# A change to a kernel

A Trainium2 kernel in raw Bass for eight cores. Each change is traced through the code before it is run; then its result is given, and at the end why.

## The inputs

From the reference program:

~~~python
kernel_name = 'mk_seq_preln_d1_jaxref_1024_be196f'
def setup_inputs(seed: int = 0):
    np.random.seed(seed)
    _w = jnp.asarray
    def _L0_attn_setup():
        import jax, jax.numpy as jnp
        import numpy as np
        B, T, E = (2, 2048, 1024)
        H, DH = (16, 64)
        DKV = 256
        DR = 32
        def _rope(x):
            d = x.shape[-1]
            t = x.shape[-2]
            half = d // 2
            inv = 1.0 / 10000.0 ** (jnp.arange(half, dtype=jnp.float32) / half)
            ang = jnp.arange(t, dtype=jnp.float32)[:, None] * inv[None, :]
            cos, sin = (jnp.cos(ang), jnp.sin(ang))
            x1, x2 = (x[..., :half], x[..., half:])
            return jnp.concatenate([x1 * cos - x2 * sin, x2 * cos + x1 * sin], axis=-1)
        key = jax.random.key(seed)
        ks = jax.random.split(key, 9)
        s = 0.02
        return {'x': jax.random.normal(ks[0], (B, T, E), dtype=jnp.float32), 'Wq': jax.random.normal(ks[1], (E, H * DH), dtype=jnp.float32) * s, 'Wqr': jax.random.normal(ks[2], (E, H * DR), dtype=jnp.float32) * s, 'Wkr': jax.random.normal(ks[3], (E, DR), dtype=jnp.float32) * s, 'Wkvd': jax.random.normal(ks[4], (E, DKV), dtype=jnp.float32) * s, 'Wku': jax.random.normal(ks[5], (DKV, H * DH), dtype=jnp.float32) * s, 'Wvu': jax.random.normal(ks[6], (DKV, H * DH), dtype=jnp.float32) * s, 'Wo': jax.random.normal(ks[7], (E, E), dtype=jnp.float32) * s, 'lobo_log': jnp.zeros((H,), dtype=jnp.float32)}
    _L0_attn_in = _L0_attn_setup()
    def _L0_ffn_setup():
        import jax, jax.numpy as jnp
        import numpy as np
        HIDDEN = 1024
        INNER = 4096
        def _weight_quant(w):
            scale = 1.0 / jnp.clip(jnp.mean(jnp.abs(w)), 1e-05)
            wq = jnp.clip(jnp.round(w * scale), -1.0, 1.0) / scale
            return w + jax.lax.stop_gradient(wq - w)
        def _act_quant(x):
            scale = 127.0 / jnp.clip(jnp.max(jnp.abs(x), axis=-1, keepdims=True), 1e-05)
            xq = jnp.clip(jnp.round(x * scale), -128.0, 127.0) / scale
            return x + jax.lax.stop_gradient(xq - x)
        def _bitlinear(x, w):
            return jnp.einsum('bsi,oi->bso', _act_quant(x), _weight_quant(w))
        key = jax.random.key(seed)
        k0, k1, k2, k3 = jax.random.split(key, 4)
        x = jax.random.normal(k0, (4, 2048, HIDDEN), dtype=jnp.float32)
        w_gate = jax.random.normal(k1, (INNER, HIDDEN), dtype=jnp.float32) / np.sqrt(HIDDEN)
        w_up = jax.random.normal(k2, (INNER, HIDDEN), dtype=jnp.float32) / np.sqrt(HIDDEN)
        w_down = jax.random.normal(k3, (HIDDEN, INNER), dtype=jnp.float32) / np.sqrt(INNER)
        return {'x': x, 'w_gate': w_gate, 'w_up': w_up, 'w_down': w_down}
    _L0_ffn_in = _L0_ffn_setup()
    _d = {
        "L0_attn_x": _L0_attn_in["x"],
        "L0_attn_Wq": _L0_attn_in["Wq"],
        "L0_attn_Wqr": _L0_attn_in["Wqr"],
        "L0_attn_Wkr": _L0_attn_in["Wkr"],
        "L0_attn_Wkvd": _L0_attn_in["Wkvd"],
        "L0_attn_Wku": _L0_attn_in["Wku"],
        "L0_attn_Wvu": _L0_attn_in["Wvu"],
        "L0_attn_Wo": _L0_attn_in["Wo"],
        "L0_attn_lobo_log": _L0_attn_in["lobo_log"],
        "L0_ffn_w_gate": _L0_ffn_in["w_gate"],
        "L0_ffn_w_up": _L0_ffn_in["w_up"],
        "L0_ffn_w_down": _L0_ffn_in["w_down"],
    }
    _x0 = _d["L0_attn_x"]
    _d["L0_attn_x"] = jax.random.normal(jax.random.fold_in(jax.random.key(seed), 1), (16, 2048, 1024), dtype=_x0.dtype)
    del _x0
    return _d
~~~

## The kernel

This version passes the check below. Parts that the changes do not touch are left out, as marked.

~~~python
import math
from contextlib import ExitStack
import numpy as np
import ml_dtypes
import concourse.bass as bass
import concourse.mybir as mybir
from concourse.bass_utils import run_bass_kernel_spmd
# ... lines 8 to 13 stand in the diff
NCORE = 8
SEQ = 2
T = 2048
E = 1024
H, DH, DR, DKV = 16, 64, 32, 256
INNER = 4096
NST = 16
NTILE = SEQ * NST
NPAIR = H // 2
# ... lines 23 to 25 left out
MAGIC = 1.5 * 2.0 ** 23
def host_constants():
# ... lines 28 to 35 left out
    ang = np.arange(T, dtype=np.float64)[None, :] * inv[:, None]
    cos = np.concatenate([np.cos(ang), np.cos(ang)], axis=0)
    sin = np.concatenate([-np.sin(ang), np.sin(ang)], axis=0)
    c["c_tabq"] = np.concatenate(
        [np.full((DH, T), SCALE), cos * SCALE, sin * SCALE],
        axis=0).astype(np.float32)
    c["c_tabk"] = np.concatenate(
        [np.tile(cos, (4, 1)), np.tile(sin, (4, 1))],
        axis=1).astype(np.float32)
    return c
def build_program():
# ... lines 47 to 50 left out
    def din(name, shape, dtype):
        d[name] = nc.dram_tensor(name, shape, dtype, kind="ExternalInput").ap()
    def dscr(name, shape, dtype):
        return nc.dram_tensor(name, shape, dtype, kind="Internal").ap()
# ... lines 55 to 62 left out
    din("wgT", [E, INNER], F32)
    din("wuT", [E, INNER], F32)
    din("wdT", [INNER, E], F32)
# ... lines 66 to 68 left out
    din("c_tabq", [128, T], F32)
    din("c_tabk", [128, 2 * T], F32)
    out_d = nc.dram_tensor("out", [SEQ, T, E], F32, kind="ExternalOutput").ap()
    attnT_scr = dscr("attnT_scr", [SEQ, NPAIR, 128, T], BF16)
    w8_scr = dscr("w8_scr", [3, 128, 32768], FP8)
    wo_scr = dscr("wo_scr", [128, 8 * E], BF16)
    def sb(name, shape, dtype, scope=ctx):
        return scope.enter_context(nc.sbuf_tensor(name, shape, dtype))
    def pst(name, shape, dtype, scope=ctx):
        return scope.enter_context(nc.psum_tensor(name, shape, dtype))
    def sem(name):
        return ctx.enter_context(nc.semaphore(name))
    def sems(name, n):
        return [sem("%s%d" % (name, b)) for b in range(n)]
    def need(eng, s, n):
        if n > 0:
            eng.wait_ge(s, n)
    class Own:
        def __init__(self, name):
            self.s = sem(name)
            self.n = 0
        def count(self, inst):
            self.n += 1
            return inst.then_inc(self.s, 1)
        def settle(self, eng):
            if self.n:
                eng.wait_ge(self.s, self.n)
    vown = Own("vector_done")
    gown = Own("gpsimd_done")
    c_ident = sb("sb_c_ident", [128, 128], BF16)
    c_mask = sb("sb_c_mask", [128, 128], BF16)
    c_onesf = sb("sb_c_onesf", [128, 128], F32)
# ... lines 101 to 107 stand in the diff
    const_in = sem("const_in")
    lobo_exp = sem("lobo_exp")
    with nc.Block() as blk:
        @blk.sync
        def _(sync):
            for name, buf in (("c_ident", c_ident), ("c_mask", c_mask),
                              ("c_onesf", c_onesf), ("lobo4", lb4)):
                sync.dma_start(out=buf[:], in_=d[name]).then_inc(const_in, 16)
            sync.wait_ge(const_in, 16 * 4)
        @blk.scalar
        def _(scalar):
            scalar.wait_ge(const_in, 16 * 4)
            scalar.activation(out=c4[:], in_=lb4[:],
                              func=AF.Exp).then_inc(lobo_exp, 1)
        @blk.vector
        def _(vector):
            vown.count(vector.memset(epsc[:], EPS))
    att = ExitStack()
    hT = sb("hT", [128, 8 * T], BF16, att)
    V = sb("V", [128, NST * E], BF16, att)
    latT = sb("latT", [128, 2 * T], BF16, att)
# ... lines 129 to 132 left out
    wq32 = sb("wq32", [128, 8 * 256], F32, att)
    wqb = [sb("wqb%d" % b, [128, 8 * 256], BF16, att) for b in range(2)]
    QT = [[sb("QT%d%d" % (b, h), [128, T], BF16, att) for h in range(2)]
          for b in range(2)]
    KT = [[sb("KT%d%d" % (b, h), [128, T], BF16, att) for h in range(2)]
          for b in range(2)]
    tabq = sb("tabq", [128, T], F32, att)
    S = pst("S", [128, 4096], F32, att)
    hT3 = hT[:].rearrange("p (k t) -> p k t", k=8)
    latT3 = latT[:].rearrange("p (k t) -> p k t", k=2)
    a_x_in, a_st, a_std, a_h = (sems("a_x_in", 3), sem("a_stats"),
                                sem("a_std"), sem("a_h"))
    a_hT = sems("a_hT", 2)
    a_w_in, a_w = sems("a_w_in", 6), sem("a_w_bf16")
    a_wo_in, a_wo, a_wo_out = sems("a_wo_in", 2), sem("a_wo"), sems(
        "a_wo_out", 2)
    a_tab, a_kr_out = sem("a_tab_in"), sem("a_kr_out")
    a_lat_ps, a_lat = sem("a_lat_ps"), sem("a_lat")
    a_kr_ps, a_kr, a_krd = sem("a_kr_ps"), sem("a_kr_read"), sem("a_kr_done")
    a_v_ps, a_v = sem("a_v_ps"), sem("a_v")
    q_ps, q_ev = sem("q_ps"), sem("q_evicted")
    k_ps, k_ev = sem("k_ps"), sem("k_evicted")
    wq_in, wq_bf = sem("wq_in"), sem("wq_bf16")
    w_row, w_sum, w_mean = sem("w_row"), sem("w_sum"), sem("w_mean")
    def q_matmuls(tensor, ps, P, hd, c):
        for k in range(8):
            a = 256 * k + 128 * hd
            mm = tensor.matmul(
# ... lines 161 to 164 left out
    def k_matmuls(tensor, ps, p, hd, c):
        for k in range(2):
            a = E * k + 64 * (2 * p + hd)
            mm = tensor.matmul(
# ... lines 169 to 172 left out
    def q_evict(vector, ps, P, hd, c):
        vector.tensor_tensor(QT[P % 2][hd][:, 512 * c:512 * (c + 1)],
                             ps[:, 0:512], tabq[:, 512 * c:512 * (c + 1)],
                             ALU.mult).then_inc(q_ev, 1)
# ... lines 177 to 179 left out
    def load_wq(sync, P):
        p = P % NPAIR
        sync.dma_start(
            out=wq32[:].rearrange("p (k n) -> p k n", k=8),
            in_=d["wqp"].rearrange("(k p) n -> p k n", p=128)[
                :, :, 256 * p:256 * (p + 1)]).then_inc(wq_in, 16)
    def stage_prologue(s):
        sc = ExitStack()
# ... lines 188 to 202 left out
        with nc.Block() as blk:
            @blk.sync
            def _(sync):
# ... lines 206 to 227 left out
                for i in range(NST):
# ... lines 229 to 236 left out
                    if i == 4:
                        sync.wait_ge(wq_bf, P0 + 1)
# ... lines 239 to 256 left out
            def _(gpsimd):
                if s == 0:
                    for b, (src, dst) in enumerate(
# ... lines 260 to 262 left out
                        gpsimd.tensor_copy(out=dst[:],
                                           in_=src[:]).then_inc(a_w, 1)
                for x in range(2):
                    gpsimd.wait_ge(wq_in, 16 * (P0 + x + 1))
                    gpsimd.tensor_copy(out=wqb[x][:],
                                       in_=wq32[:]).then_inc(wq_bf, 1)
# ... lines 269 to 276 left out
            def _(vector):
# ... lines 278 to 292 left out
                def hidden(i):
# ... lines 294 to 299 left out
                    vector.tensor_scalar(
                        out=hb[i % 2][:], in0=xb[i % 3][:],
                        scalar1=mv[:, 2 * i:2 * i + 1],
                        scalar2=rs[:, i:i + 1], op0=ALU.subtract,
                        op1=ALU.mult).then_inc(a_h, 1)
                def rope(c):
# ... lines 306 to 309 left out
                    vown.count(vector.tensor_tensor(
                        kra[64:128, :], S[64:128, 1024:1536],
                        tabk[64:128, 512 * c:512 * (c + 1)], ALU.mult))
                    vector.tensor_tensor(
                        krb[64:128, :], S[64:128, 1536:2048],
                        tabk[64:128, T + 512 * c:T + 512 * (c + 1)],
                        ALU.mult).then_inc(a_kr, 1)
                    vown.settle(vector)
                    vector.wait_ge(a_kr, g + 1)
                    vector.tensor_tensor(
                        KT[0][0][64:128, 512 * c:512 * (c + 1)],
                        kra[64:128, :], krb[64:128, :],
                        ALU.add).then_inc(a_krd, 1)
                    vector.wait_ge(a_krd, g + 1)
                    for b, h in ((0, 1), (1, 0), (1, 1)):
                        vown.count(vector.tensor_copy(
# ... lines 326 to 328 left out
                for i in range(1, NST):
# ... lines 330 to 332 left out
                        rope(i // 4 - 2)
                hidden(NST - 1)
                for c in (2, 3):
                    rope(c)
                if s == 0:
                    vector.wait_ge(a_tab, 16)
                for m in range(8):
                    c, hd = divmod(m, 2)
# ... lines 341 to 351 stand in the diff
                        scalar1=1.0 / (INNER * E), scalar2=EPS, op0=ALU.mult,
                        op1=ALU.max))
                    vown.settle(vector)
                    vector.reciprocal(sw[:, 0:3], mw[:, 0:3]).then_inc(
                        w_mean, 1)
            @blk.scalar
            def _(scalar):
                def roots(c):
                    for i in range(4 * c, 4 * c + 4):
                        scalar.wait_ge(a_st, NST * s + i + 1)
# ... lines 362 to 365 left out
                def evict(c):
                    g = 4 * s + c
                    scalar.wait_ge(a_lat_ps, g + 1)
                    scalar.copy(
                        out=latT3[:, :, 512 * c:512 * (c + 1)],
                        in_=S[:, 0:1024].rearrange("p (k t) -> p k t", k=2)
                    ).then_inc(a_lat, 1)
                    for i in range(4 * c, 4 * c + 4):
                        scalar.wait_ge(a_v_ps, NST * s + i + 1)
                        scalar.copy(out=V[:, E * i:E * (i + 1)],
                                    in_=S[:, 2048:3072]).then_inc(a_v, 1)
# ... lines 377 to 386 left out
                for m in range(8):
                    c, hd = divmod(m, 2)
# ... lines 389 to 391 left out
            def _(tensor):
                for c in range(4):
# ... lines 394 to 399 left out
                    for m in range(2):
                        for k in range(8):
                            mm = tensor.matmul(
# ... lines 403 to 408 left out
                    mm.then_inc(a_lat_ps, 1)
                    need(tensor, a_kr, g)
                    for m in range(2):
                        for k in range(8):
                            mm = tensor.matmul(
# ... lines 414 to 417 left out
                                rhs=hT[:, T * k + 512 * c:
                                       T * k + 512 * (c + 1)],
                                start=(k == 0), stop=(k == 7))
                    mm.then_inc(a_kr_ps, 1)
                    tensor.wait_ge(a_lat, g + 1)
                    for i in range(4 * c, 4 * c + 4):
                        need(tensor, a_v, NST * s + i)
                        for k in range(2):
                            for n in range(2):
                                mm = tensor.matmul(
                                    out=S[:, 2048 + 512 * n:
                                          2048 + 512 * (n + 1)],
                                    lhsT=latT[:, T * k + 128 * i:
                                              T * k + 128 * i + 128],
# ... lines 432 to 434 left out
                        mm.then_inc(a_v_ps, 1)
                tensor.wait_ge(wq_bf, P0 + 1)
                for m in range(8):
                    c, hd = divmod(m, 2)
                    need(tensor, k_ev, 8 * P0 + m)
                    k_matmuls(tensor, S[:, 3072:3584], 0, hd,
                              c).then_inc(k_ps, 1)
                    need(tensor, q_ev, 8 * P0 + m)
                    q_matmuls(tensor, S[:, 3584:4096], P0, hd, c).then_inc(
                        q_ps, 1)
                if s == 1:
                    tensor.wait_ge(w_row, 3)
                    tensor.matmul(out=S[:, 0:3], lhsT=c_onesf[:],
                                  rhs=prow[:, 0:3], start=True,
                                  stop=True).then_inc(w_sum, 1)
        sc.close()
    NG = 64
    class Unit:
        pass
# ... lines 454 to 461 stand in the diff
            if Gl < NG:
# ... lines 463 to 469 stand in the diff
                    npiece += 1
                    u.pieces.append((ring, col, min(1024, u.ki - col),
                                     hold[ring], npiece))
                    hold[ring] = (("exp", npiece),)
# ... lines 474 to 488 stand in the diff
    pv_ps = sem("pv_ps")
# ... lines 490 to 591 stand in the diff
                    for b in range(3):
                        sync.wait_ge(t_out[b], 16 * 32)
            @blk.tensor
            def _(tensor):
                def hold_for(waits):
                    for name, n in waits:
                        tensor.wait_ge(released[name], n)
                def scores(u):
                    q = QT[u.P % 2][u.hd]
                    kt = KT[u.P % 2][u.hd]
                    for slot, col, w, waits, k in u.pieces:
                        hold_for(waits)
                        o = 1024 * slot
                        for b in range(0, w, 512):
                            ww = min(512, w - b)
                            end = col + b + ww == u.ki
                            mm = tensor.matmul(
                                out=S[:, o + b:o + b + ww],
                                lhsT=q[:, 128 * u.i:128 * u.i + 128],
                                rhs=kt[:, col + b:col + b + ww],
                                start=True, stop=not end)
                        if end:
                            mm = tensor.matmul(
                                out=S[:, o + w - 128:o + w], lhsT=c_ident[:],
                                rhs=c_mask[:], start=False, stop=True)
# ... lines 617 to 634 stand in the diff
                        for part, src in enumerate((hi, lo)):
                            mm = tensor.matmul(
                                out=S[:, o + 128 * r:o + 128 * r + 128],
                                lhsT=src[Gl % 2][:, 128 * r:128 * r + 128],
# ... lines 639 to 645 stand in the diff
                            u = unit(Gl, n4)
                            if u.n == 0:
# ... lines 648 to 654 stand in the diff
                            slot, waits = kq_slot[m]
                            tensor.wait_ge(wq_bf, P + 1)
                            hold_for(waits)
                            o = 1024 * slot
                            k_matmuls(tensor, S[:, o:o + 512], P % NPAIR, hd,
# ... lines 660 to 746 stand in the diff
                            u = unit(Gl, n4)
                            U = 32 * u.P + u.n
                            scalar.wait_ge(s_nm, U + 1)
# ... lines 750 to 803 stand in the diff
                        h3 = hi[b][:].rearrange("p (u c) -> p u c", u=4)
                        l3 = lo[b][:].rearrange("p (u c) -> p u c", u=4)
                        gown.count(gpsimd.tensor_copy(out=h3, in_=rb))
# ... lines 807 to 832 stand in the diff
        stage_attention(s)
    att.close()
    ffn = ExitStack()
    f_w_in, f_wo_in = sems("f_w_in", 12), sem("f_wo_in")
    f_at_in, f_x_in = sems("f_at_in", 2), sems("f_x_in", 2)
    f_o_ps, f_x2, f_h2 = sem("f_o_ps"), sem("f_x2"), sem("f_h2")
    f_xq, f_xqT = sem("f_xq"), sems("f_xqT", 2)
    f_g_ps, f_u_ps, f_d_ps = sem("f_g_ps"), sem("f_u_ps"), sem("f_d_ps")
    f_gate, f_gup, f_q, f_gT = (sem("f_gate"), sem("f_gup"), sem("f_gupq"),
                                sem("f_gT"))
    f_o, f_out = sem("f_o"), sems("f_out", 2)
    f_var, f_std = sem("f_var"), sem("f_std")
# ... lines 845 to 869 left out
    with nc.Block() as blk:
# ... lines 871 to 932 left out
        def _(tensor):
            def project(t):
                tensor.wait_ge(f_at_in[t % 2], 16 * (t // 2 + 1))
                need(tensor, f_x2, t)
                for k in range(8):
                    for n in range(2):
                        mm = tensor.matmul(
# ... lines 940 to 943 left out
                mm.then_inc(f_o_ps, 1)
            tensor.wait_ge(f_wo_in, 16)
            project(0)
            for t in range(NTILE + 1):
                if t < NTILE:
                    tensor.wait_ge(f_xqT[t % 2], 16 * (t // 2 + 1))
                    for Q in range(4):
                        u = 4 * t + Q
                        for x, ps, wsb, free, done in (
# ... lines 953 to 957 left out
                            for k in range(8):
                                for n in range(2):
                                    a = INNER * k + 1024 * Q + 512 * n
                                    mm = tensor.matmul(
# ... lines 962 to 966 left out
                            mm.then_inc(done, 1)
                        if Q == 1 and t + 1 < NTILE:
                            project(t + 1)
                if t > 0:
# ... lines 971 to 975 left out
                    for k in range(32):
                        for n in range(2):
                            a = E * k + 512 * n
                            mm = tensor.matmul(
# ... lines 980 to 983 left out
                    mm.then_inc(f_d_ps, 1)
# ... lines 985 to 1003 left out
        def _(vector):
            def hidden(t):
# ... lines 1006 to 1008 left out
                vector.tensor_tensor(x2t[:], psO[:], xb[t % 2][:],
                                     ALU.add).then_inc(f_x2, 1)
# ... lines 1011 to 1048 left out
                vector.tensor_scalar(
                    out=xq[:], in0=h2[:], scalar1=MAGIC, scalar2=None,
                    op0=ALU.subtract).then_inc(f_xq, 1)
            def product(t, Q):
# ... lines 1053 to 1057 left out
                vector.tensor_tensor(gup[:, q4], psU[:], gates[u % 2][:],
                                     ALU.mult).then_inc(f_gup, 1)
# ... lines 1060 to 1063 left out
            def rounding(t):
# ... lines 1065 to 1082 left out
                for Q in range(4):
# ... lines 1084 to 1088 left out
                    vector.tensor_scalar(
                        out=gupq[:, q4], in0=gup[:, q4], scalar1=MAGIC,
                        scalar2=None, op0=ALU.subtract).then_inc(f_q, 1)
            def output(t):
# ... lines 1093 to 1095 left out
                vector.scalar_tensor_tensor(
                    out=osb[t % 2][:], in0=psD[:], scalar=fd[:, t:t + 1],
                    in1=x2[t % 3][:], op0=ALU.mult, op1=ALU.add).then_inc(
# ... lines 1099 to 1150 left out
~~~

## The check

Each version is built for the chip and then run in the instruction-level simulator with its race detector on. The run must end, and the outputs must be finite and agree with the reference within bounds. A version can fail by a data race, a semaphore race, a deadlock, NaN or inf, wrong values, a read of memory that it has not written, or a refusal by the build. The simulator fills memory that was never written with NaN and refuses most reads of bytes that still belong to an earlier tile.

## Change 1, to the kernel above

~~~diff
--- before.py
+++ after.py
@@ -8,6 +8,7 @@
 F32 = mybir.dt.float32
 BF16 = mybir.dt.bfloat16
 FP8 = mybir.dt.float8e4
+U32 = mybir.dt.uint32
 AF = mybir.ActivationFunctionType
 ALU = mybir.AluOpType
 AX = mybir.AxisListType
@@ -101,7 +102,6 @@
     c4 = sb("c4", [128, 32], F32)
     lb4 = sb("lb4", [128, 32], F32)
     epsc = sb("epsc", [128, 1], F32)
-    accb = sb("accb", [128, 48], F32)
     prow = sb("prow", [128, 4], F32)
     mw = sb("mw", [128, 4], F32)
     sw = sb("sw", [128, 4], F32)
@@ -341,11 +341,6 @@
                     vector.wait_ge(q_ps, 8 * P0 + m + 1)
                     q_evict(vector, S[:, 3584:4096], P0, hd, c)
                 if s == 1:
-                    for wi in range(3):
-                        vector.tensor_reduce(
-                            out=prow[:, wi:wi + 1],
-                            in_=accb[:, 16 * wi:16 * wi + 16], axis=AX.X,
-                            op=ALU.add).then_inc(w_row, 1)
                     vector.wait_ge(w_sum, 1)
                     vown.count(vector.tensor_scalar(
                         out=mw[:, 0:3], in0=S[:, 0:3],
@@ -454,8 +449,8 @@
     units, kq_slot, pv_slot = [], {}, {}
     ring = 0
     npiece = 0
-    for Gg in range(SEQ * NG + SEQ):
-        sq, Gl = divmod(Gg, NG + 1)
+    for Gg in range(SEQ * (NG + 2)):
+        sq, Gl = divmod(Gg, NG + 2)
         if Gl == 0:
             hold = [(), (), (), ()]
         for n4 in range(4):
@@ -463,7 +458,8 @@
                 u = Unit()
                 u.P = NPAIR * sq + Gl // 8
                 u.n = 4 * (Gl % 8) + n4
-                u.i, u.hd = u.n // 2, u.n % 2
+                u.hd, u.r = n4 // 2, 1 - n4 % 2
+                u.i = 15 - Gl % 8 if u.r else Gl % 8
                 u.ki = 128 * (u.i + 1)
                 u.pieces = []
                 for col in range(0, u.ki, 1024):
@@ -474,15 +470,15 @@
                     ring = (ring + 1) % 4
                 u.last = npiece
                 units.append(u)
-            if n4 == 1 and Gl < NG - 8:
+            if n4 == 1 and Gl >= 2:
+                g = NG * sq + Gl - 2
+                pv_slot[g] = (ring, hold[ring])
+                hold[ring] = (("at", g + 1),)
+                ring = (ring + 1) % 4
+            if n4 == 3 and Gl < NG - 8:
                 m = 8 * (NPAIR * sq + Gl // 8 + 1) + Gl % 8
                 kq_slot[m] = (ring, hold[ring])
                 hold[ring] = (("q", m + 1), ("k", m + 1))
-                ring = (ring + 1) % 4
-            if n4 == 3 and Gl >= 1:
-                g = NG * sq + Gl - 1
-                pv_slot[g] = (ring, hold[ring])
-                hold[ring] = (("at", g + 1),)
                 ring = (ring + 1) % 4
     s_ps, s_nm, s_exp = sem("scores_ps"), sem("s_negmax"), sem("s_exp")
     p_T = sems("p_transposed", 4)
@@ -490,102 +486,91 @@
     d_sum, d_rec, d_hl = sem("den_sum"), sem("den_rec"), sem("den_hilo")
     r_ps, r_sb = sem("r_ps"), sem("r_sb")
     at_sb, at_out = sem("at_sb"), sems("at_out", 2)
-    w_in, w_abs = sems("w_abs_in", 2), sem("w_abs")
+    w_in, w_pos, w_abs = sems("w_abs_in", 4), sem("w_pos"), sem("w_abs")
     t_in, t_c, t_q, t_out = (sems("t_in", 4), sem("t_c"), sem("t_q"),
                              sems("t_out", 3))
     released = {"exp": s_exp, "q": q_ev, "k": k_ev, "at": at_sb}
     def weight_piece(c):
-        wi, k = divmod(c, 16)
-        w3 = d[("wgT", "wuT", "wdT")[wi]].rearrange("(k p) n -> p k n", p=128)
-        if wi == 2:
-            return w3[:, 2 * k:2 * k + 2, :]
-        return w3[:, k // 2:k // 2 + 1, 2048 * (k % 2):2048 * (k % 2 + 1)]
-    def ternary_count(Gl):
-        return (0, 1, 1, 1, 2, 2, 2, 3)[Gl % 8] if Gl < NG else 0
+        wi, a = divmod(c, 32)
+        w = d[("wgT", "wuT", "wdT")[wi]]
+        k, off = divmod(1024 * a, w.shape[1])
+        return w.rearrange("(k p) n -> p k n", p=128)[:, k, off:off + 1024]
+    def pieces_of(Gl):
+        a = 3 * (Gl // 2) + Gl % 2
+        return range(a, a + 1 + Gl % 2) if 0 <= Gl < NG else range(0)
     def stage_attention(s):
         sc = ExitStack()
-        Pb = [sb("P%d_%d" % (s, b), [128, T], BF16, sc) for b in range(4)]
-        PT = [[sb("PT%d_%d%d" % (s, b, h), [128, NST * 256], BF16, sc)
+        Pb = [sb("P%d_%d" % (s, b), [128, 1024 if b % 2 else T], BF16, sc)
+              for b in range(4)]
+        PT = [[sb("PT%d_%d%d" % (s, b, h), [128, 24 * 128], BF16, sc)
                for h in range(2)] for b in range(2)]
-        PT4 = [[PT[b][h][:].rearrange("p (r j q) -> p r j q", r=2, q=128)
-                for h in range(2)] for b in range(2)]
         nm = sb("nm%d" % s, [128, 8], F32, sc)
         nmt = sb("nmt%d" % s, [128, 4], F32, sc)
-        den = [sb("den%d_%d" % (s, b), [128, 8], F32, sc) for b in range(2)]
+        den = [sb("den%d_%d" % (s, b), [128, 6], F32, sc) for b in range(2)]
         dsum = [sb("dsum%d_%d" % (s, b), [128, 4], F32, sc) for b in range(2)]
         rec = [sb("rec%d_%d" % (s, b), [128, 4], F32, sc) for b in range(2)]
         hi = [sb("hi%d_%d" % (s, b), [128, 256], BF16, sc) for b in range(2)]
         lo = [sb("lo%d_%d" % (s, b), [128, 256], BF16, sc) for b in range(2)]
         Rs = sb("Rs%d" % s, [128, 256], F32, sc)
         atb = [sb("atb%d_%d" % (s, b), [128, 256], BF16, sc) for b in range(2)]
+        wr = [sb("wr%d_%d" % (s, b), [128, 1024], F32, sc) for b in range(4)]
         if s == 0:
-            wst = [sb("wst%d" % b, [128, 2048], F32, sc) for b in range(2)]
+            acc = sb("wacc", [128, 1024], F32, sc)
         else:
-            wr = [sb("wr%d" % b, [128, 1024], F32, sc) for b in range(4)]
             w8 = [sb("w8o%d" % b, [128, 1024], FP8, sc) for b in range(3)]
         def unit(Gl, n4):
             return units[32 * NPAIR * s + 4 * Gl + n4]
         with nc.Block() as blk:
             @blk.sync
             def _(sync):
-                stat = 0
-                tl = ts = 0
+                def load_weights(Gl):
+                    for c in pieces_of(Gl):
+                        if s == 0:
+                            need(sync, w_abs, c - 3)
+                        else:
+                            need(sync, t_q, c - 3)
+                        sync.dma_start(
+                            out=wr[c % 4][:], in_=weight_piece(c)).then_inc(
+                                (w_in if s == 0 else t_in)[c % 4], 16)
+                load_weights(0)
                 for Gl in range(NG + 2):
                     Gg = NG * s + Gl
                     for n4 in range(4):
                         if Gl < NG:
                             u = unit(Gl, n4)
                             sync.wait_ge(s_exp, u.last)
-                            if n4 < 2:
+                            if n4 == 0:
                                 need(sync, pv_ps, Gg - 1)
-                            r = n4 // 2
+                            o = 1024 * u.r
                             sync.dma_start_transpose(
-                                out=PT4[Gl % 2][u.hd][:, r, 0:u.i + 1, :],
+                                out=PT[Gl % 2][u.hd][:, o:o + u.ki].rearrange(
+                                    "p (j q) -> p j q", q=128),
                                 in_=Pb[n4][:, 0:u.ki]).then_inc(p_T[n4], 16)
                         if n4 == 0 and Gl % 8 == 1 and Gl < NG - 16:
                             P = NPAIR * s + Gl // 8 + 2
                             sync.wait_ge(wq_bf, P)
                             load_wq(sync, P)
-                        if n4 == 1 and Gl >= 2:
+                        if n4 == 2 and Gl >= 2:
                             p, g = divmod(Gl - 2, 8)
                             sync.wait_ge(at_sb, Gg - 1)
                             sync.dma_start(
-                                out=attnT_scr[s, p, :,
-                                              256 * g:256 * (g + 1)],
-                                in_=atb[Gl % 2][:]).then_inc(
-                                    at_out[Gl % 2], 16)
-                        if s == 0 and n4 == 3 and Gl < NG and Gl % 8 >= 2:
-                            need(sync, w_abs, stat - 1)
-                            sync.dma_start(
-                                out=wst[stat % 2][:].rearrange(
-                                    "p (k n) -> p k n",
-                                    k=(2 if stat >= 32 else 1)),
-                                in_=weight_piece(stat)).then_inc(
-                                    w_in[stat % 2], 16)
-                            stat += 1
-                        if s == 1 and n4 == 0:
-                            for x in range(ternary_count(Gl)):
-                                wi, a = divmod(tl, 32)
-                                src = d[("wgT", "wuT", "wdT")[wi]]
-                                k0, off = divmod(1024 * a, src.shape[1])
-                                need(sync, t_q, tl - 3)
-                                sync.dma_start(
-                                    out=wr[tl % 4][:],
-                                    in_=src.rearrange(
-                                        "(k p) n -> p k n", p=128)[
-                                            :, k0, off:off + 1024]).then_inc(
-                                                t_in[tl % 4], 16)
-                                tl += 1
-                        if s == 1 and n4 == 3 and Gl >= 1:
-                            for x in range(ternary_count(Gl - 1)):
-                                wi, a = divmod(ts, 32)
-                                sync.wait_ge(t_q, ts + 1)
+                                out=attnT_scr[s, p].rearrange(
+                                    "p (i q) -> p i q", q=128)[
+                                        :, g:16 - g:15 - 2 * g, :],
+                                in_=atb[Gl % 2][:].rearrange(
+                                    "p (r q) -> p r q", r=2)).then_inc(
+                                        at_out[Gl % 2], 16)
+                        if n4 == 2:
+                            load_weights(Gl + 1)
+                        if s == 1 and n4 == 3:
+                            for c in pieces_of(Gl - 1):
+                                wi, a = divmod(c, 32)
+                                sync.wait_ge(t_q, c + 1)
                                 sync.dma_start(
                                     out=w8_scr[wi, :, 1024 * a:
                                                1024 * (a + 1)],
-                                    in_=w8[ts % 3][:]).then_inc(
-                                        t_out[ts % 3], 16)
-                                ts += 1
+                                    in_=w8[c % 3][:]).then_inc(
+                                        t_out[c % 3], 16)
                 for b in range(2):
                     sync.wait_ge(at_out[b], 16 * (NG // 2) * (s + 1))
                 if s == 1:
@@ -617,18 +602,28 @@
                         mm.then_inc(s_ps, 1)
                 def pv(Gl, o):
                     p, g = divmod(Gl, 8)
-                    J = 2 * g + 2
-                    for j in range(J):
-                        r0 = 1 if j == J - 1 else 0
+                    for j in range(16 - g):
                         for hd in range(2):
                             a = E * j + 64 * (2 * p + hd)
-                            mm = tensor.matmul(
-                                out=S[64 * hd:64 * hd + 64,
-                                      o + 128 * r0:o + 256].rearrange(
-                                          "p (r q) -> p r q", q=128),
-                                lhsT=V[:, a:a + 64],
-                                rhs=PT4[Gl % 2][hd][:, r0:2, j, :],
-                                start=(j == 0), stop=(j == J - 1))
+                            pt = PT[Gl % 2][hd]
+                            if j <= g:
+                                mm = tensor.matmul(
+                                    out=S[64 * hd:64 * hd + 64,
+                                          o:o + 256].rearrange(
+                                              "p (r q) -> p r q", q=128),
+                                    lhsT=V[:, a:a + 64],
+                                    rhs=pt[:, 0:2048].rearrange(
+                                        "p (r j q) -> p r j q", r=2,
+                                        q=128)[:, :, j, :],
+                                    start=(j == 0), stop=False)
+                            else:
+                                mm = tensor.matmul(
+                                    out=S[64 * hd:64 * hd + 64,
+                                          o + 128:o + 256],
+                                    lhsT=V[:, a:a + 64],
+                                    rhs=pt[:, 1024 + 128 * j:
+                                           1152 + 128 * j],
+                                    start=False, stop=(j == 15 - g))
                     mm.then_inc(pv_ps, 1)
                 def reciprocals(Gl, o):
                     for r in range(2):
@@ -639,7 +634,7 @@
                                 rhs=c_ident[:], start=(part == 0),
                                 stop=(part == 1))
                     mm.then_inc(r_ps, 1)
-                for Gl in range(NG + 1):
+                for Gl in range(NG + 2):
                     Gg = NG * s + Gl
                     for n4 in range(4):
                         if Gl < NG:
@@ -648,7 +643,15 @@
                                 tensor.wait_ge(q_ev, 8 * (u.P + 1))
                                 tensor.wait_ge(k_ev, 8 * (u.P + 1))
                             scores(u)
-                        if n4 == 1 and Gl < NG - 8:
+                        if n4 == 1 and Gl >= 2:
+                            slot, waits = pv_slot[Gg - 2]
+                            hold_for(waits)
+                            tensor.wait_ge(d_hl, Gg - 1)
+                            reciprocals(Gl - 2, 1024 * slot + 512)
+                            for b in range(4):
+                                tensor.wait_ge(p_T[b], 16 * (Gg - 1))
+                            pv(Gl - 2, 1024 * slot)
+                        if n4 == 3 and Gl < NG - 8:
                             P = NPAIR * s + Gl // 8 + 1
                             m = 8 * P + Gl % 8
                             c, hd = divmod(Gl % 8, 2)
@@ -660,87 +663,94 @@
                                       c).then_inc(k_ps, 1)
                             q_matmuls(tensor, S[:, o + 512:o + 1024], P, hd,
                                       c).then_inc(q_ps, 1)
-                        if n4 == 3 and Gl >= 1:
-                            slot, waits = pv_slot[Gg - 1]
-                            for b in range(4):
-                                tensor.wait_ge(p_T[b], 16 * Gg)
-                            hold_for(waits)
-                            pv(Gl - 1, 1024 * slot)
-                            tensor.wait_ge(d_hl, Gg)
-                            reciprocals(Gl - 1, 1024 * slot + 512)
             @blk.vector
             def _(vector):
-                tq = 0
+                def maximum(u):
+                    U = 32 * u.P + u.n
+                    col = nm[:, U % 8:U % 8 + 1]
+                    if len(u.pieces) == 1:
+                        o = 1024 * u.pieces[0][0]
+                        vector.wait_ge(s_ps, u.last)
+                        vector.tensor_reduce(
+                            out=col, in_=S[:, o:o + u.ki], axis=AX.X,
+                            op=ALU.max, negate=True).then_inc(s_nm, 1)
+                        return
+                    h = 2 * u.hd
+                    need(vector, s_nm, U - 1)
+                    for x, (slot, c0, w, waits, k) in enumerate(u.pieces):
+                        o = 1024 * slot
+                        vector.wait_ge(s_ps, k)
+                        vown.count(vector.tensor_reduce(
+                            out=nmt[:, h + x:h + x + 1], in_=S[:, o:o + w],
+                            axis=AX.X, op=ALU.max, negate=True))
+                    vown.settle(vector)
+                    vector.tensor_tensor(col, nmt[:, h:h + 1],
+                                         nmt[:, h + 1:h + 2],
+                                         ALU.min).then_inc(s_nm, 1)
+                def magnitude(c):
+                    w = wr[c % 4][:].bitcast(U32)
+                    vector.wait_ge(w_in[c % 4], 16 * (c // 4 + 1))
+                    vector.tensor_scalar(
+                        out=w, in0=w, scalar1=0x7fffffff, scalar2=None,
+                        op0=ALU.bitwise_and).then_inc(w_pos, 1)
+                def ternary(c):
+                    vector.wait_ge(t_c, c + 1)
+                    need(vector, t_out[c % 3], 16 * (c // 3))
+                    vector.tensor_scalar(
+                        out=w8[c % 3][:], in0=wr[c % 4][:], scalar1=-1.0,
+                        scalar2=None, op0=ALU.max,
+                        saturate=False).then_inc(t_q, 1)
                 for Gl in range(NG + 2):
                     Gg = NG * s + Gl
                     for n4 in range(4):
                         if Gl < NG:
-                            u = unit(Gl, n4)
-                            U = 32 * u.P + u.n
-                            col = nm[:, U % 8:U % 8 + 1]
-                            if len(u.pieces) == 1:
-                                o = 1024 * u.pieces[0][0]
-                                vector.wait_ge(s_ps, u.last)
-                                vector.tensor_reduce(
-                                    out=col, in_=S[:, o:o + u.ki], axis=AX.X,
-                                    op=ALU.max, negate=True).then_inc(s_nm, 1)
-                            else:
-                                h = 2 * (U % 2)
-                                need(vector, s_nm, U - 1)
-                                for x, (slot, c0, w, waits, k) in enumerate(
-                                        u.pieces):
-                                    o = 1024 * slot
-                                    vector.wait_ge(s_ps, k)
-                                    vown.count(vector.tensor_reduce(
-                                        out=nmt[:, h + x:h + x + 1],
-                                        in_=S[:, o:o + w],
-                                        axis=AX.X, op=ALU.max, negate=True))
-                                vown.settle(vector)
-                                vector.tensor_tensor(
-                                    col, nmt[:, h:h + 1],
-                                    nmt[:, h + 1:h + 2],
-                                    ALU.min).then_inc(s_nm, 1)
-                        if n4 == 0 and Gl >= 2:
+                            maximum(unit(Gl, n4))
+                        if n4 == 1 and Gl >= 2:
                             b = Gl % 2
                             o = 1024 * pv_slot[Gg - 2][0]
                             vector.wait_ge(r_sb, Gg - 1)
+                            vector.wait_ge(pv_ps, Gg - 1)
                             need(vector, at_out[b], 16 * ((Gg - 2) // 2))
                             vector.tensor_tensor(
                                 atb[b][:], S[:, o:o + 256], Rs[:],
                                 ALU.mult).then_inc(at_sb, 1)
-                        if n4 == 1 and Gl < NG - 8:
+                        if n4 == 1 and 1 <= Gl <= NG:
+                            b = (Gl - 1) % 2
+                            vector.wait_ge(d_sum, Gg)
+                            vector.reciprocal(rec[b][:],
+                                              dsum[b][:]).then_inc(d_rec, 1)
+                        if n4 % 2 == 1:
+                            x = n4 // 2
+                            if s == 0:
+                                for c in pieces_of(Gl)[x:x + 1]:
+                                    magnitude(c)
+                            else:
+                                for c in pieces_of(Gl - 1)[x:x + 1]:
+                                    ternary(c)
+                        if s == 0 and n4 == 3 and Gl in (22, 43, 64):
+                            wi = Gl // 21 - 1
+                            vector.wait_ge(w_abs, 32 * (wi + 1))
+                            vector.tensor_reduce(
+                                out=prow[:, wi:wi + 1], in_=acc[:], axis=AX.X,
+                                op=ALU.add).then_inc(w_row, 1)
+                        if n4 == 3 and Gl < NG - 8:
                             P = NPAIR * s + Gl // 8 + 1
                             m = 8 * P + Gl % 8
                             c, hd = divmod(Gl % 8, 2)
                             o = 1024 * kq_slot[m][0] + 512
                             vector.wait_ge(q_ps, m + 1)
                             q_evict(vector, S[:, o:o + 512], P, hd, c)
-                        if n4 == 1 and 1 <= Gl <= NG:
-                            b = (Gl - 1) % 2
-                            vector.wait_ge(d_sum, Gg)
-                            vector.reciprocal(rec[b][:],
-                                              dsum[b][:]).then_inc(d_rec, 1)
-                        if s == 1 and n4 == 2 and Gl >= 1:
-                            for x in range(ternary_count(Gl - 1)):
-                                vector.wait_ge(t_c, tq + 1)
-                                need(vector, t_out[tq % 3], 16 * (tq // 3))
-                                vector.tensor_scalar(
-                                    out=w8[tq % 3][:], in0=wr[tq % 4][:],
-                                    scalar1=-1.0, scalar2=None, op0=ALU.max,
-                                    saturate=False).then_inc(t_q, 1)
-                                tq += 1
             @blk.scalar
             def _(scalar):
-                stat = 0
                 if s == 0:
                     scalar.wait_ge(lobo_exp, 1)
-                for Gl in range(NG + 1):
+                for Gl in range(NG + 2):
                     Gg = NG * s + Gl
                     for n4 in range(4):
-                        if n4 == 3 and Gl >= 1:
-                            o = 1024 * pv_slot[Gg - 1][0] + 512
-                            scalar.wait_ge(r_ps, Gg)
-                            need(scalar, at_sb, Gg - 1)
+                        if n4 == 0 and Gl >= 2:
+                            o = 1024 * pv_slot[Gg - 2][0] + 512
+                            scalar.wait_ge(r_ps, Gg - 1)
+                            need(scalar, at_sb, Gg - 2)
                             scalar.copy(out=Rs[:],
                                         in_=S[:, o:o + 256]).then_inc(r_sb, 1)
                         if Gl < NG:
@@ -750,54 +760,75 @@
                             need(scalar, p_T[n4], 16 * (U // 4))
                             for x, (slot, c0, w, waits, k) in enumerate(
                                     u.pieces):
+                                a = 4 + u.hd if x else 2 * u.r + u.hd
                                 scalar.activation(
                                     out=Pb[n4][:, c0:c0 + w],
                                     in_=S[:, 1024 * slot:1024 * slot + w],
                                     func=AF.Exp,
                                     bias=nm[:, U % 8:U % 8 + 1],
-                                    accum_out=den[Gl % 2][
-                                        :, 4 * x + n4:4 * x + n4 + 1]
+                                    accum_out=den[Gl % 2][:, a:a + 1]
                                 ).then_inc(s_exp, 1)
-                        if n4 == 1 and Gl < NG - 8:
+                        if n4 == 3 and Gl < NG - 8:
                             P = NPAIR * s + Gl // 8 + 1
                             m = 8 * P + Gl % 8
                             c, hd = divmod(Gl % 8, 2)
                             o = 1024 * kq_slot[m][0]
                             scalar.wait_ge(k_ps, m + 1)
                             k_evict(scalar, S[:, o:o + 512], P, hd, c)
-                        if s == 0 and n4 == 3 and Gl >= 1 \
-                                and (Gl - 1) % 8 >= 2:
-                            scalar.wait_ge(w_in[stat % 2],
-                                           16 * (stat // 2 + 1))
-                            scalar.activation(
-                                out=wst[stat % 2][:], in_=wst[stat % 2][:],
-                                func=AF.Abs,
-                                accum_out=accb[:, stat:stat + 1]).then_inc(
-                                    w_abs, 1)
-                            stat += 1
             @blk.gpsimd
             def _(gpsimd):
-                tq = 0
                 if s == 1:
                     gpsimd.wait_ge(w_mean, 1)
+                def sum_of_magnitudes(c):
+                    wi, a = divmod(c, 32)
+                    w = wr[c % 4]
+                    gpsimd.wait_ge(w_pos, c + 1)
+                    if a == 0:
+                        need(gpsimd, w_row, wi)
+                        gpsimd.tensor_copy(out=acc[:],
+                                           in_=w[:]).then_inc(w_abs, 1)
+                        return
+                    gpsimd.wait_ge(w_abs, c)
+                    gpsimd.tensor_tensor(acc[:], acc[:], w[:],
+                                         ALU.add).then_inc(w_abs, 1)
+                def rounded(c):
+                    wi = c // 32
+                    w = wr[c % 4]
+                    gpsimd.wait_ge(t_in[c % 4], 16 * (c // 4 + 1))
+                    gown.count(gpsimd.tensor_scalar(
+                        out=w[:], in0=w[:], scalar1=sw[:, wi:wi + 1],
+                        scalar2=MAGIC, op0=ALU.mult, op1=ALU.add))
+                    gown.settle(gpsimd)
+                    gpsimd.tensor_scalar(
+                        out=w[:], in0=w[:], scalar1=MAGIC, scalar2=1.0,
+                        op0=ALU.subtract, op1=ALU.min).then_inc(t_c, 1)
                 for Gl in range(NG + 1):
                     Gg = NG * s + Gl
+                    b = (Gl - 1) % 2
                     if Gl >= 1:
-                        b = (Gl - 1) % 2
-                        p, g = divmod(Gl - 1, 8)
-                        u = unit(Gl - 1, 3)
-                        gpsimd.wait_ge(s_exp, u.last)
+                        p = (Gl - 1) // 8
+                        gpsimd.wait_ge(s_exp, unit(Gl - 1, 3).last)
                         need(gpsimd, d_rec, Gg - 2)
-                        if g >= 4:
-                            gown.count(gpsimd.tensor_tensor(
-                                dsum[b][:], den[b][:, 0:4], den[b][:, 4:8],
-                                ALU.add))
-                            gown.settle(gpsimd)
+                        gown.count(gpsimd.tensor_tensor(
+                            dsum[b][:], den[b][:, 0:4],
+                            c4[:, 4 * p:4 * p + 4], ALU.add))
+                        gown.settle(gpsimd)
                         gpsimd.tensor_tensor(
-                            dsum[b][:],
-                            dsum[b][:] if g >= 4 else den[b][:, 0:4],
-                            c4[:, 4 * p:4 * p + 4], ALU.add).then_inc(
-                                d_sum, 1)
+                            dsum[b][:, 2:4], dsum[b][:, 2:4], den[b][:, 4:6],
+                            ALU.add).then_inc(d_sum, 1)
+                    if Gl % 8 == 2 and Gl < NG - 16:
+                        P = NPAIR * s + Gl // 8 + 2
+                        gpsimd.wait_ge(wq_in, 16 * (P + 1))
+                        need(gpsimd, q_ps, 8 * (P - 1))
+                        gpsimd.tensor_copy(out=wqb[P % 2][:],
+                                           in_=wq32[:]).then_inc(wq_bf, 1)
+                    if s == 0:
+                        for c in pieces_of(Gl - 1):
+                            sum_of_magnitudes(c)
+                    else:
+                        for c in pieces_of(Gl):
+                            rounded(c)
+                    if Gl >= 1:
                         gpsimd.wait_ge(d_rec, Gg)
                         need(gpsimd, r_ps, Gg - 2)
                         rb = rec[b][:].unsqueeze(2).to_broadcast([128, 4, 64])
@@ -807,26 +838,6 @@
                         gown.settle(gpsimd)
                         gpsimd.tensor_tensor(l3, rb, h3,
                                              ALU.subtract).then_inc(d_hl, 1)
-                    if Gl % 8 == 2 and Gl < NG - 16:
-                        P = NPAIR * s + Gl // 8 + 2
-                        gpsimd.wait_ge(wq_in, 16 * (P + 1))
-                        need(gpsimd, q_ps, 8 * (P - 1))
-                        gpsimd.tensor_copy(out=wqb[P % 2][:],
-                                           in_=wq32[:]).then_inc(wq_bf, 1)
-                    if s == 1:
-                        for x in range(ternary_count(Gl)):
-                            wi = tq // 32
-                            w = wr[tq % 4]
-                            gpsimd.wait_ge(t_in[tq % 4], 16 * (tq // 4 + 1))
-                            gown.count(gpsimd.tensor_scalar(
-                                out=w[:], in0=w[:], scalar1=sw[:, wi:wi + 1],
-                                scalar2=MAGIC, op0=ALU.mult, op1=ALU.add))
-                            gown.settle(gpsimd)
-                            gpsimd.tensor_scalar(
-                                out=w[:], in0=w[:], scalar1=MAGIC,
-                                scalar2=1.0, op0=ALU.subtract,
-                                op1=ALU.min).then_inc(t_c, 1)
-                            tq += 1
         sc.close()
     for s in range(SEQ):
         stage_prologue(s)
~~~

### Trace

1. Hunks in order.
 - `U32` is added, and `accb` with its three prologue reductions is removed.
 - The ring plan changes: `NG + 2` groups per sequence, units remapped to `u.hd, u.r`, pv planned at n4=1 two groups late, kq moved to n4=3.
 - `w_in` gets four semaphores and `w_pos` is new. `weight_piece` and `pieces_of` serve both sequences.
 - `Pb` (odd ones 1024 wide), `PT` (3072 columns) and `den` (6 columns) shrink. `wr` exists in both sequences, `wacc` in s=0.
 - Sync, tensor, vector, scalar and gpsimd streams are reordered accordingly. The Abs pass moves from scalar to vector plus gpsimd.

2. Unit shapes. n4=0 and 2 have r=1, i=15-g, so ki = 2048 (g=0) down to 1152 (g=7): always two pieces. n4=1 and 3 have r=0, ki = 128..1024: one piece, which fits the 1024-wide odd `Pb`. Each group has 6 pieces. The den column is `4 + u.hd if x else 2 * u.r + u.hd`: 2,4 / 0 / 3,5 / 1, all six written. Column 2r+hd keeps hd in its low bit, as the old n4 = 2r+hd did, so `c4[:, 4 * p:4 * p + 4]` and the r slices of hi/lo still match.

3. PT. r=0 fills 0..ki≤1024 and r=1 fills 1024..1024+ki≤3072. pv for j≤g reads 128j and 1024+128j; beyond that it reads 1024+128j up to 3072 at j=15. Tile r=0 has g+1 blocks and r=1 has 16-g, so every read was transposed first. The j=0 matmul starts all 256 columns in each half of the partitions. Later ones only accumulate, which agrees with the Trainium skill's PSUM page: a write without the first flag adds where the bit is set. The two heads lie in different quadrants.

4. Ring. A full group takes u0,u0,u1,pv,u2,u2,u3,kq: eight uses of four slots. At Gl=0 the slots are 0,1 / 2 / 3,0 / 1 / kq 2. At Gl=1: 3,0 / 1 / 2,3 / 0 / kq 1. At Gl=2: 2,3 / 0 / pv 1 / 2,3 / 0 / kq 1. From Gl=56 kq is absent, so Gl=57 takes 1,2 / 3 / pv 0 / 1,2 / 3. Each hold names the use four earlier.

5. Does scalar's early wait close a cycle? At Gl, n4=0 it waits `r_ps` ≥ Gg-1 before the exp of unit 0, while tensor issues that reciprocal only after scores(Gl,1). Unit 1's slot was last used by an earlier group: u3 of Gl-1 in steady state, the second u2 piece of Gl-1 at Gl=57. Neither needs exp(Gl,0). The pv slot waits for kq of Gl-1, or u3 at Gl=57. Tensor also waits `d_hl` ≥ Gg-1, from gpsimd trip Gl-1, which needs vector's reciprocal at Gl-1, n4=1. All of it lies earlier, so no cycle.

6. PSUM sharing. Reciprocals go to 1024*slot+512 and pv to 1024*slot: two banks. Scalar copies the first while tensor writes the second. Vector's product waits `r_sb` and the added `pv_ps` ≥ Gg-1, and the slot is freed only by `at_sb`. Closed.

7. Small-buffer reuse.
 - `Rs` waits `at_sb` ≥ Gg-2, the product of group Gl-3.
 - `den[Gl%2]` is rewritten after `r_ps` ≥ Gg-1, which follows gpsimd's reading for Gl-2.
 - `rec[b]` is rewritten after the product at the same n4=1, whose `r_sb` implies `d_hl` ≥ Gg-1, past the former reader.
 - The first `dsum` add is settled by `gown.settle(gpsimd)` before columns 2:4 are updated.
 - `nmt` pairs by hd recur after four units, and `need(vector, s_nm, U - 1)` covers that.

8. PT overwrite. Only n4=0 now carries `need(sync, pv_ps, Gg - 1)`. The other three transposes are issued later by the same sequencer, so the passed wait precedes them. pv(Gl-2) itself waits for all four `p_T` counts. The next transpose on a `p_T` follows an exp that waited for the previous full 16, so two never mix on one semaphore. Closed.

9. Output slice `g:16 - g:15 - 2 * g` gives g and 15-g: 0,15 at g=0 and 7,8 at g=7; the next element, 30-3g, is not below 16-g. `at_out` counts (Gg-2)//2 earlier stores of that parity. The order r=0, r=1 agrees with `atb`.

10. Weight pieces. Even Gl=2k has piece 3k, odd has 3k+1 and 3k+2; Gl=63 has 94,95, so 96 in all. `wgT` walks k=a//4 with four offsets and `wdT` walks k=a. Group Gl's load is issued at Gl-1, n4=2 and needs c-4 finished. For c=5 (Gl=3) in s=0 it needs w_abs≥2: gpsimd at trip 2 sums piece 1, whose `w_pos` vector gave at Gl=1. In s=1 it needs t_q≥2, given at vector Gl=2, n4=1. Both precede. `w_in[c % 4]` has one DMA in flight at a time.

11. Accumulator turnover. Piece 31 and piece 32 both belong to group 21, so gpsimd trip 22 adds 31, then waits w_row≥1 for 32. Vector at Gl=22, n4=3 waits w_abs≥32, already reached by piece 31. Sync at Gl=22 loads 34,35 and needs at most 32. Could gpsimd's stop keep vector from reaching n4=3? Vector's only `d_sum` wait is at n4=1, and trip 22 posts it before the weights. At Gl=43 it is piece 63, done in trip 43; at Gl=64 piece 95. `wi` is 0,1,2. `prow` is complete when the second prologue's `w_row` 3 is awaited.

12. Legality. `magnitude` views `wr` as uint32 with `0x7fffffff`. The Trainium skill's page on DVE scalar operands says an immediate in raw-bit mode is a raw 32-bit pattern and AND is exact, so the sign bit is cleared in place. How the builder encodes this integer is not printed; the rule supports it. Gpsimd copy and add touch SBUF only.

13. s=1 rounding. Rounded pieces of Gl in gpsimd trip Gl need a load issued at Gl-1. Ternary follows at Gl (n4=1 and 3), and the store at sync n4=3. `t_out[c % 3]` for c-3 was stored two groups before. The last ternary is at Gl=64, within `NG + 2`; `t_out` ends at 32 stores each.

14. Prologue neighbour. With vector's reductions gone, tensor writes `S[:, 0:3]` after `a_lat` covered scalar's reading of bank 0; vector's `rope` reads other banks. `prow` needs only w_row. Space falls: Pb -4 KiB, PT -8 KiB, s=0 weights 20 for 16 KiB.

15. Weighing. No cycle, unordered access or wrong index was found. The riskiest access is the early reciprocal and pv sharing a ring slot with scalar ahead of the exps. It is closed by `vector.wait_ge(pv_ps, Gg - 1)` and by the slot order of step 4. Residual doubt lies in the integer immediate and the stepped DRAM slice. The forecast is a pass.

Verdict before the run: it passes the check (chance of passing: 83 in 100).

### Result

The version passed the check. It also gave the right result on a Trainium2 chip.

## Why change 1 passed

A near version deadlocked:

~~~text
DeadlockException: Deadlock detected!
simulate(): machine quiescent with 5 timeline(s) still parked — deadlock:
  Core 0: PL waits for DVE, DVE waits for ACT, ACT waits for PE, PE waits for PL.
  Core 0: PL is stuck at I-9392 (EventSemaphore, just before kernel.py:788): w_row (Sem139) is 0 and must be >= 1. DVE I-6715 (TensorReduce, kernel.py:733) would add 1, but comes 20 instructions after I-6695, where DVE is stuck; 2 more instructions would add to it.
[cut]
~~~

From that version to this one:

~~~diff
--- before.py
+++ after.py
@@ -728,5 +728,5 @@
                                 for c in pieces_of(Gl - 1)[x:x + 1]:
                                     ternary(c)
-                        if s == 0 and n4 == 3 and Gl in (23, 44, 65):
+                        if s == 0 and n4 == 3 and Gl in (22, 43, 64):
                             wi = Gl // 21 - 1
                             vector.wait_ge(w_abs, 32 * (wi + 1))
~~~

It could most easily have broken at the turnover of `acc`. `pieces_of(21)` is pieces 31 and 32, so gpsimd's trip 22 adds 31, then waits `need(gpsimd, w_row, wi)` with 1 before it overwrites `acc` with piece 32. That trip's `d_hl` increment, the 22nd, comes only after the weights. Vector's reduction must therefore be reachable without it.

At `Gl in (22, 43, 64)` it is: vector at Gl=22 needs `r_sb` ≥ 21, which rests on `d_hl` 21 from trip 21, `d_sum` 22, posted by trip 22 before the weights, and `w_abs` 32, given by piece 31.

At 23, vector first meets `vector.wait_ge(r_sb, Gg - 1)` with 22. Scalar gives it after `r_ps` 22, tensor gives that after `d_hl` 22, and gpsimd stands before it. The message prints this ring and names `w_row` at 0, needing 1; the other three semaphores are not named, but the printed streams give these: scalar posts to vector only through `r_sb`, and at this trip tensor's `d_hl` holds back `r_ps`. Values 44 and 65 look harmless: piece 64 follows in trip 44, where vector's Gl=44 needs only `d_hl` 43, and nothing follows piece 95 (not run alone).

The deciding rule is from the code: in-order streams with blocking waits must not form a cycle.

The trace in hindsight. One step slips. Step 13 says that the ternary of group Gl's pieces follows at Gl, but vector's `for c in pieces_of(Gl - 1)[x:x + 1]` and sync's `pieces_of(Gl - 1)` put that ternary and its store at Gl+1. Step 10 and step 13's own last ternary at Gl=64 use the right trip, so the verdict did not rest on it. Step 11 decided it: it placed pieces 31 and 32 in one gpsimd trip, found `w_abs` 32 reached by piece 31, and asked whether gpsimd's stop could keep vector from n4=3. It answered with `d_sum` alone; the other path, `r_sb` through `d_hl` 21 at Gl=22, rests on step 5, which derives `d_hl` ≥ Gg-1 from trip Gl-1. Step 15 ranked the early reciprocal as riskiest, while the near version broke at the turnover. The result settles the doubts on the integer immediate and the stepped DRAM slice, in the simulator and, since the output was right there, on the chip. Step 12 left the builder's encoding unseen; step 14 rests partly on left-out prologue lines.

To carry over. When one engine's stream blocks on another's reduction between two of its own posts, check that the reducing stream reaches that reduction without needing the later post, at the trip where both pieces fall together.
